# A change to a kernel

A Trainium2 kernel in raw Bass. Each change is traced through the code before it is run; then its result is given, and at the end why.

## The kernel

This version passes the check below. Parts that the changes do not touch are left out, as marked.

~~~python
import concourse.bass as bass
from concourse import mybir
from contextlib import ExitStack
FP = mybir.dt.float32
BF = mybir.dt.bfloat16
I32 = mybir.dt.int32
ALU = mybir.AluOpType
ACT = mybir.ActivationFunctionType
AX = mybir.AxisListType
N = 3125
E = 50000
D = 256
# ... lines 13 to 17 left out
P = 125
NT = N // P
EW = 256
NROW = -(-E // EW)
STEPS = NROW + NT - 1
Q = STEPS // 2
SLOTS = 2 * EW
U = 4
ITERS = STEPS // U
C = H * NR
# ... lines 28 to 35 stand in the diff
    def done(self, ins):
        self.n += 1
        ins.then_inc(self.sem, 1)
        self.eng.wait_ge(self.sem, self.at + self.n)
    def turn(self, i, each):
        self.at, self.n = i * each, 0
def sbuf(ctx, nc, name, shape, dt):
    return ctx.enter_context(nc.sbuf_tensor(name, shape, dt))
def semaphores(ctx, nc, prefix):
    made = []
    def sem(name):
        made.append(nc.alloc_semaphore(prefix + name))
        return made[-1]
    def give_back():
        nc.clear_and_free_semaphores(made)
        nc.all_engine_barrier()
    ctx.callback(give_back)
    return sem
class Persistent:
    def __init__(self, ctx, nc):
# ... lines 56 to 58 left out
        self.iota = sbuf(ctx, nc, "iota", [128, 2 * P], FP)
        self.ones = sbuf(ctx, nc, "ones", [128, 128], FP)
        self.eps = sbuf(ctx, nc, "eps", [128, 1], FP)
        self.tile_q = sbuf(ctx, nc, "tile_q", [1, STEPS], I32)
        self.tile_acc = sbuf(ctx, nc, "tile_acc", [1, STEPS], I32)
        self.idx0 = sbuf(ctx, nc, "idx0", [128, STEPS, 2], I32)
        self.idx1 = sbuf(ctx, nc, "idx1", [128, STEPS, 2], I32)
        self.dcol = sbuf(ctx, nc, "dcol", [128, STEPS, 2], FP)
        self.ecol = sbuf(ctx, nc, "ecol", [128, STEPS, 2], FP)
        self.same = sbuf(ctx, nc, "same", [Q, SLOTS], BF)
        self.same_b = sbuf(ctx, nc, "same_b", [Q, SLOTS], BF)
        self.next_b = sbuf(ctx, nc, "next_b", [Q, SLOTS], BF)
        self.next_in = sbuf(ctx, nc, "next_in", [Q, SLOTS], BF)
        self.next_out = sbuf(ctx, nc, "next_out", [Q, SLOTS], BF)
        self.pm = sbuf(ctx, nc, "pm", [Q, SLOTS], BF)
        self.sm = sbuf(ctx, nc, "sm", [Q, SLOTS], BF)
        self.pm_b = sbuf(ctx, nc, "pm_b", [Q, SLOTS], BF)
        self.sm_b = sbuf(ctx, nc, "sm_b", [Q, SLOTS], BF)
        self.etm = sbuf(ctx, nc, "etm", [Q, NR * SLOTS], BF)
        self.whole = sbuf(ctx, nc, "whole", [32, 4, Q], FP)
        self.Hn = sbuf(ctx, nc, "Hn", [P, NT, D], FP)
        self.X1 = sbuf(ctx, nc, "X1", [P, NT, D], FP)
        self.Qs = sbuf(ctx, nc, "Qs", [128, NT, 3, D], BF)
        self.acc = sbuf(ctx, nc, "acc", [P, NT, ACCW], FP)
        self.cnt = sbuf(ctx, nc, "cnt", [P, NT, NR], FP)
        dram = lambda name, shape, dt: nc.dram_tensor(name, shape, dt, kind="Internal").ap()
        self.edges = dram("edges", [NROW, 4, EW], I32)
        self.meta = dram("meta", [STEPS, 2, EW], BF)
        self.kv0 = dram("kv0", [N, 2 * D], FP)
        self.kv1 = dram("kv1", [N * NR, 2 * D], FP)
        self.vst = dram("vst", [STEPS, 128, 2, D], FP)
    def edge_tensors(self, ctx, nc, layer):
        self.S = sbuf(ctx, nc, f"S{layer}", [128, STEPS, 2, H], FP)
# ... lines 92 to 103 stand in the diff
        thr = sb("thr", [NT, 1], FP)
        start = sb("start", [NT, 1], FP)
        kio = sb("kio", [NT, STEPS], FP)
        M = sb("M", [NT, STEPS], FP)
        krow = sb("krow", [Q, 2], FP)
        jcol = sb("jcol", [Q, 2], FP)
        jP = sb("jP", [Q, 2], FP)
        jf = sb("jf", [1, STEPS], FP)
        rowi = sb("rowi", [Q, 2], I32)
        rowf = sb("rowf", [Q, 2], FP)
        ER = sb("ER", [Q, 2, 4, EW], I32)
        EF = sb("EF", [Q, 4, 2, EW], FP)
        dloc = sb("dloc", [Q, 2, EW], FP)
        valid = sb("valid", [Q, 2, EW], FP)
        key = sb("key", [Q, SLOTS], FP)
        se = sb("se", [Q, SLOTS], FP)
        ne = sb("ne", [Q, SLOTS], FP)
        metab = sb("metab", [Q, 2, 2, EW], BF)
        wcol = sb("wcol", [Q, 2], FP)
        wbc = sb("wbc", [Q, 2, 32], FP)
        psA = ps("psA", [128, 512])
        psB = ps("psB", [128, 512])
# ... lines 126 to 139 stand in the diff
        cols_in_ready = sem("cols_in_ready")
        cols_ready = sem("cols_ready")
        wbc_ready = sem("wbc_ready")
        whole_ready = sem("whole_ready")
        meta_ready = sem("meta_ready")
        meta_stored = sem("meta_stored")
        x_loaded = sem("x_loaded")
        pool_own = sem("pool_own")
# ... lines 148 to 154 stand in the diff
            t.done(nc.gpsimd.memset(g.ident[:, :], 0.0))
            t.done(nc.gpsimd.affine_select(out=g.ident[:, :], in_=g.ident[:, :], compare_op=ALU.not_equal, fill=1.0,
                                           base=1, pattern=[[-1, 132]], channel_multiplier=1))
            t.done(nc.gpsimd.iota(g.part[:, :], pattern=[[0, 1]], base=0, channel_multiplier=1,
                                  allow_small_or_imprecise_dtypes=True))
            t.done(nc.gpsimd.iota(g.iota[:, :], pattern=[[0, 2], [1, P]], base=0, channel_multiplier=0,
                                  allow_small_or_imprecise_dtypes=True))
            t.done(nc.gpsimd.iota(thr[:, :], pattern=[[0, 1]], base=0, channel_multiplier=P,
                                  allow_small_or_imprecise_dtypes=True))
            t.done(nc.gpsimd.iota(kio[:, :], pattern=[[1, STEPS]], base=0, channel_multiplier=0,
# ... lines 165 to 171 stand in the diff
                    out=ER[:, b, :, :].rearrange("q a e -> q (a e)"), out_offset=None,
                    in_=g.edges.rearrange("r a e -> r (a e)"),
# ... lines 174 to 190 stand in the diff
            sp.wait_ge(meta_stored, 32)
        @block.scalar
        def _(act):
            act.dma_start(g.X1[:, :, :], x.rearrange("(t p) d -> p t d", p=P)).then_inc(x_loaded, 16)
            act.wait_ge(x_loaded, 16)
        @block.tensor
        def _(pe):
            pe.wait_ge(last_ready, 1)
            nc.tensor.matmul(psA[:, 0:NROW], g.ones[0:1, :], last[0:1, :], start=True, stop=True).then_inc(last_bc, 1)
            pe.wait_ge(m_ready, 1)
            Mb = M[:, :].rearrange("n (q b) -> n b q", b=2)
            for b in range(2):
                nc.tensor.matmul(psB[0:Q, b:b + 1], Mb[:, b, :], g.ones[0:NT, 0:1], start=True, stop=True)
            nc.tensor.matmul(psC[:, 0:STEPS], g.ones[0:NT, :], M[:, :], start=True, stop=True).then_inc(j_ready, 1)
            pe.wait_ge(key_ready, 1)
            nc.tensor.matmul(psA[0:Q, 0:1], g.ident[0:Q, 0:Q], key[:, SLOTS - 1:SLOTS], start=True, stop=True)
# ... lines 207 to 209 left out
            for n, rows in enumerate((EF[:, 1], EF[:, 0], dloc, EF[:, 3])):
# ... lines 211 to 218 left out
                ins = nc.tensor.transpose(psB[0:32, 128 * n:128 * n + Q], wbc[:, n, :], g.eye(Q))
            ins.then_inc(whole_ready, 1)
        @block.vector
        def _(dve):
            t = Tally(dve, dve_own)
# ... lines 224 to 231 stand in the diff
            nc.vector.memset(ne[:, :], 0.0).then_inc(last_ready, 1)
            dve.wait_ge(const_ready, 1)
            dve.wait_ge(last_bc, 1)
            t.done(nc.vector.tensor_scalar(g.negpart[:, :], g.part[:, :], -1.0, None, ALU.mult))
            t.done(nc.vector.tensor_scalar(below[:, :], psA[0:NT, 0:NROW], thr[:, 0:1], None, ALU.is_lt))
            t.done(nc.vector.reduce_sum(start[:, :], below[:, :], axis=AX.X))
            t.done(nc.vector.tensor_tensor(start[:, :], start[:, :], g.part[0:NT, :], ALU.add))
# ... lines 239 to 241 left out
            t.done(nc.vector.tensor_tensor(rowf[:, :], krow[:, :], jcol[:, :], ALU.subtract))
            nc.vector.tensor_copy(rowi[:, :], rowf[:, :]).then_inc(rowi_ready, 1)
            t.done(nc.vector.tensor_scalar(jP[:, :], jcol[:, :], float(P), None, ALU.mult))
            t.done(nc.vector.tensor_scalar(jf[:, :], psC[0:1, 0:STEPS], -1.0, float(3 * D), ALU.add, ALU.mult))
            t.done(nc.vector.tensor_copy(g.tile_q[:, :], jf[:, :]))
            t.done(nc.vector.tensor_scalar(jf[:, :], psC[0:1, 0:STEPS], -1.0, float(ACCW), ALU.add, ALU.mult))
# ... lines 248 to 251 left out
            for b in range(2):
                t.done(nc.vector.tensor_scalar(dloc[:, b, :], EF[:, 0, b, :], jP[:, b:b + 1], None, ALU.subtract))
            t.done(nc.vector.tensor_scalar(valid[:, :, :], dloc[:, :, :], 0.0, None, ALU.is_ge))
            t.done(nc.vector.scalar_tensor_tensor(valid[:, :, :], dloc[:, :, :], float(P - 1), valid[:, :, :],
# ... lines 256 to 262 left out
            t.done(nc.vector.scalar_tensor_tensor(EF[:, 0, :, :], EF[:, 1, :, :], float(NR), EF[:, 3, :, :],
                                                  ALU.mult, ALU.add))
            nc.vector.memset(wbc[:, :, :], 0.0).then_inc(cols_in_ready, 1)
            for r in range(NR):
                er = EF[:, 3, :, :].rearrange("q b e -> q (b e)")
                t.done(nc.vector.tensor_scalar(g.etm[:, r * SLOTS:(r + 1) * SLOTS], er, float(r), None, ALU.is_equal))
            dve.wait_ge(key_shifted, 1)
            t.done(nc.vector.tensor_tensor(se[:, 1:SLOTS], key[:, 1:SLOTS], key[:, 0:SLOTS - 1], ALU.is_equal))
            t.done(nc.vector.tensor_tensor(se[:, 0:1], psA[0:Q, 0:1], key[:, 0:1], ALU.is_equal))
            t.done(nc.vector.tensor_copy(ne[:, 0:SLOTS - 1], se[:, 1:SLOTS]))
            t.done(nc.vector.tensor_copy(g.next_in[:, :], ne[:, :]))
            t.done(nc.vector.tensor_scalar(g.next_out[:, :], ne[:, :], -1.0, 1.0, ALU.mult, ALU.add))
            t.done(nc.vector.tensor_tensor(ne[:, SLOTS - 1:SLOTS], psA[0:Q, 1:2], key[:, SLOTS - 1:SLOTS], ALU.is_equal))
# ... lines 276 to 282 left out
            t.done(nc.vector.tensor_copy(wbc[:, 0, :], g.pm[:, SLOTS - 1:SLOTS].to_broadcast([Q, 32])))
            nc.vector.tensor_copy(wbc[:, 1, :], g.sm[:, 0:1].to_broadcast([Q, 32])).then_inc(wbc_ready, 1)
            dve.wait_ge(cols_ready, 1)
            for n, col in enumerate((g.idx0, g.idx1, g.dcol, g.ecol)):
                t.done(nc.vector.tensor_copy(col[:, :, :].rearrange("p (q b) f -> p b f q", b=2),
                                             psT[n][:, 0:4 * Q].rearrange("p (b f q) -> p b f q", b=2, f=2)))
            dve.wait_ge(whole_ready, 1)
# ... lines 290 to 309 stand in the diff
        sem = semaphores(ctx, nc, "")
        Wt = sb("p_W", [128, 2, 3, D], FP)
        bias = sb("p_bias", [P, 3 * D], FP)
        qe = sb("p_qe", [P, D], FP)
        stats = sb("p_stats", [P, NU, 6], FP)
# ... lines 315 to 321 left out
        rest = sb("p_rest", [P, NU, D], FP)
        psT = [ctx.enter_context(nc.psum_tensor(f"p_psT{s}", [128, 512], FP)) for s in range(2)]
        psM = [[ctx.enter_context(nc.psum_tensor(f"p_psM{s}{c}", [128, 512], FP)) for c in range(2)] for s in range(2)]
# ... lines 325 to 339 left out
        waited = sem("p_waited")
        query_ready = sem("p_query_ready")
        dve_own = sem("p_dve_own")
        block = ctx.enter_context(nc.Block())
# ... lines 344 to 347 left out
        def _(sp):
            for n, (W, b) in enumerate(((Wq, bq), (Wk, bk), (Wv, bv))):
                sp.dma_start(Wt[:, :, n, :], W.rearrange("(c k) n -> k c n", c=2)).then_inc(w_loaded, 16)
                sp.dma_start(bias[:, n * D:(n + 1) * D], row_bc(b, P)).then_inc(w_loaded, 16)
            sp.dma_start(qe[:, :], row_bc(query, P)).then_inc(w_loaded, 16)
            with sp.Fori(0, NIT) as i:
                for u in range(NU):
                    sp.wait_ge(qkv_ready, i * NU + u + 1)
                    sp.dma_start(kvt[:, bass.ds(i * NU + u, 1), :], qkv[:, u:u + 1, D:3 * D]).then_inc(kv_stored[u], 16)
            for u in range(NU):
                sp.wait_ge(kv_stored[u], 16 * NIT)
        @block.scalar
        def _(act):
# ... lines 361 to 366 left out
            def move(i, u, first):
# ... lines 368 to 371 left out
                nc.scalar.copy(flat(enhT[:, u, :, :]), psT[u % 2][:, 0:2 * P]).then_inc(enhT_ready, 1)
# ... lines 373 to 375 left out
                nc.scalar.copy(Q2[:, bass.ds(k * 3 * D + D, D)], rest[:, u, :]).then_inc(q2_ready, 1)
            def turn(i, first, last):
                if not last:
                    moments(i + 1)
                for u in range(NU):
                    if not last:
                        relu(i + 1, u)
                    move(i, u, first)
# ... lines 384 to 391 left out
        def _(pool):
            with pool.Fori(0, NIT) as i:
                for u in range(NU):
                    k = i * NU + u
                    pool.wait_ge(q1_ready, k + 1)
                    nc.gpsimd.tensor_tensor(rest[:, u, :], qkv[:, u, 0:D], Q2[:, bass.ds(k * 3 * D, D)],
                                            ALU.subtract).then_inc(rest_ready, 1)
                    pool.wait_ge(q2_ready, k + 1)
                    nc.gpsimd.tensor_tensor(Q2[:, bass.ds(k * 3 * D + 2 * D, D)], rest[:, u, :],
                                            Q2[:, bass.ds(k * 3 * D + D, D)], ALU.subtract).then_inc(q3_ready, 1)
        @block.vector
        def _(dve):
            t = Tally(dve, dve_own)
            LN = 2
            def moments(i):
# ... lines 407 to 410 left out
                dve.sem_inc(waited, 1)
# ... lines 412 to 416 left out
            def normalise(i, u, first):
# ... lines 418 to 420 left out
                nc.vector.tensor_scalar(norm[:, u, :], tile(X2, k, D), mv[:, u, 0:1], rstd[:, u:u + 1],
                                        ALU.subtract, ALU.mult).then_inc(norm_ready, 1)
# ... lines 423 to 437 left out
            def turn(i, first, last):
                if not last:
                    moments(i + 1)
                for u in range(NU):
                    if not last:
                        normalise(i + 1, u, False)
                    move(i, u, first)
# ... lines 445 to 455 left out
        def _(pe):
            pe.wait_ge(w_loaded, 16 * 7)
            def project(i, first):
                for u in range(NU):
                    k = i * NU + u
                    pe.wait_ge(enh_ready, k + 1)
                    if not first or u >= 2:
                        pe.wait_ge(enhT_ready, k - back(u) + 1)
# ... lines 464 to 468 left out
                    if not first or u >= 2:
                        pe.wait_ge(qkv_ready, k - back(u) + 1)
# ... lines 471 to 477 left out
def score_phase(nc, g, layer, table, rel_w):
    L = f"s{layer}_"
    with ExitStack() as ctx:
        sb = lambda name, shape, dt: sbuf(ctx, nc, L + name, shape, dt)
        sem = semaphores(ctx, nc, L)
# ... lines 483 to 498 left out
        waited = sem("waited")
# ... lines 500 to 508 left out
        dve_own = sem("dve_own")
        block = ctx.enter_context(nc.Block())
# ... lines 511 to 516 left out
        def _(pool):
            def gather(i, first):
                for u in range(U):
# ... lines 520 to 525 left out
                    pool.sem_inc(waited, 1)
                    for f in range(2):
                        nc.gpsimd.indirect_dma_start(
                            out=kv[:, u, f, :], out_offset=None, in_=table[:, :],
                            in_offset=bass.IndirectOffsetOnAxis(ap=idx[:, u, f:f + 1], axis=0)).then_inc(gathered[u], 16)
            loop(pool, ITERS, gather)
        @block.sync
        def _(sp):
# ... lines 534 to 549 left out
            for u in range(U):
                sp.wait_ge(v_stored[u], 16 * ITERS)
        @block.scalar
        def _(act):
            def one_hot(i, first):
                for u in range(U):
                    k = i * U + u
                    act.wait_ge(meta_loaded[u], 16 * (i + 1))
                    nc.scalar.activation(dist[:, u, :], mb[:, u, :], ACT.Abs, bias=g.negpart[0:P, :]) \
                        .then_inc(dist_ready, 1)
                    act.wait_ge(dist_ready, k + 1)
                    if not first:
                        act.wait_ge(query_ready, k - U + 1)
                    nc.scalar.activation(hot[:, u, :], dist[:, u, :], ACT.Relu, bias=g.ones[0:P, 0:1], scale=-1.0) \
                        .then_inc(hot_ready, 1)
            loop(act, ITERS, one_hot)
        @block.tensor
        def _(pe):
            if layer == 0:
                pe.wait_ge(rel_ready, 1)
            def look_up(i, first):
                for u in range(U):
                    k = i * U + u
                    base = pe.value_load(g.tile_q[0:1, bass.ds(k, 1)], min_val=0, max_val=(NT - 1) * 3 * D)
# ... lines 574 to 589 left out
        def _(dve):
# ... lines 591 to 601 left out
            def score(i, first):
                for u in range(U):
                    k = i * U + u
                    s = u % 2
                    keys = kv[:, u, :, 0:D]
# ... lines 607 to 617 left out
                    else:
                        nc.vector.tensor_tensor(p3, keys, q, ALU.mult).then_inc(prod_ready, 1)
# ... lines 620 to 624 left out
def softmax_phase(nc, g, layer, pri):
    L = f"m{layer}_"
    rels = NR if layer == 1 else 1
    with ExitStack() as ctx:
        sb = lambda name, shape, dt: sbuf(ctx, nc, L + name, shape, dt)
        sem = semaphores(ctx, nc, L)
        row = lambda h: slice(h * SLOTS, (h + 1) * SLOTS)
# ... lines 632 to 659 left out
        dve_own = sem("dve_own")
        block = ctx.enter_context(nc.Block())
        Sv = g.S[:, :, :, :].rearrange("p (q b) f h -> p h b f q", b=2)
        Wv = g.W[:, :, :, :].rearrange("p (q b) f h -> p h b f q", b=2)
        if layer == 1:
            @block.sync
            def _(sp):
                sp.dma_start(prib[:, :], pri.rearrange("r h -> (r h)").rearrange("(a c) -> a c", a=1)
                             .partition_broadcast(Q)).then_inc(pri_loaded, 16)
                sp.wait_ge(pri_loaded, 16)
        @block.tensor
        def _(pe):
# ... lines 672 to 677 left out
            for turn in range(2):
                pe.wait_ge(ends_ready, turn + 1)
# ... lines 680 to 682 left out
                pe.wait_ge(carry_ready, turn + 1)
# ... lines 684 to 695 left out
        def _(act):
            for h in range(H):
                act.wait_ge(shifted, h + 1)
                nc.scalar.activation(sc[:, row(h)], sel[:, row(h)], ACT.Exp).then_inc(exp_ready, 1)
            for h in range(H):
                act.wait_ge(w_turned, h + 1)
                nc.scalar.copy(Wv[:, h], psW[h % 2][:, 0:4 * Q].rearrange("p (b f q) -> p b f q", b=2, f=2)) \
                    .then_inc(w_moved, 1)
        @block.vector
        def _(dve):
            t = Tally(dve, dve_own)
            def reduce_rows(kind, first):
                least = -BIG if kind == "max" else 0.0
                def column(r, h, start):
# ... lines 710 to 791 left out
            for h in range(H):
                add_carries("max", h)
                nc.vector.tensor_tensor(sel[:, row(h)], sc[:, row(h)], sel[:, row(h)], ALU.subtract).then_inc(shifted, 1)
            dve.wait_ge(exp_ready, H)
            reduce_rows("sum", False)
            for h in range(H):
                add_carries("sum", h)
                t.done(nc.vector.reciprocal(sel[:, row(h)], sel[:, row(h)]))
                nc.vector.tensor_tensor(sc[:, row(h)], sc[:, row(h)], sel[:, row(h)], ALU.mult).then_inc(weights_ready, 1)
def aggregate_phase(nc, g, layer):
    L = f"a{layer}_"
    with ExitStack() as ctx:
        sb = lambda name, shape, dt: sbuf(ctx, nc, L + name, shape, dt)
        sem = semaphores(ctx, nc, L)
        width = ACCW if layer == 0 else D
# ... lines 807 to 820 left out
        block = ctx.enter_context(nc.Block())
# ... lines 822 to 825 left out
        iota = g.iota[:, :].rearrange("p (f n) -> p f n", f=2)
        @block.sync
        def _(sp):
            def load(i, first):
                for u in range(U):
                    k = i * U + u
                    if not first:
                        sp.wait_ge(wv_ready, k - U + 1)
                    sp.dma_start(v[:, u, :, :], vst[:, bass.ds(k, 1), :, :].rearrange("p k f d -> p (k f) d")) \
                        .then_inc(v_loaded[u], 16)
            loop(sp, ITERS, load)
        @block.gpsimd
        def _(pool):
            def distance(i, first):
                for u in range(U):
                    k = i * U + u
                    if not first:
                        pool.wait_ge(dist_ready, k - U + 1)
                    nc.gpsimd.tensor_tensor(diff[:, u, :, :], iota,
                                            dcol[:, bass.ds(k * 2, 2)].unsqueeze(2).to_broadcast([128, 2, P]),
                                            ALU.subtract).then_inc(diff_ready, 1)
            loop(pool, ITERS, distance)
        @block.scalar
        def _(act):
            def one_hot(i, first):
                for u in range(U):
                    k = i * U + u
                    act.wait_ge(diff_ready, k + 1)
                    if not first:
                        act.wait_ge(hot_ready, k - U + 1)
                    nc.scalar.activation(dist[:, u, :, :], diff[:, u, :, :], ACT.Abs).then_inc(dist_ready, 1)
                    act.wait_ge(dist_ready, k + 1)
                    if not first:
                        act.wait_ge(sum_ready, k - U + 1)
                    nc.scalar.activation(hot[:, u, :, :], dist[:, u, :, :], ACT.Relu, bias=g.ones[:, 0:1], scale=-1.0) \
                        .then_inc(hot_ready, 1)
            loop(act, ITERS, one_hot)
        @block.tensor
        def _(pe):
            def add_up(i, first):
                for u in range(U):
                    k = i * U + u
                    pe.wait_ge(hot_ready, k + 1)
                    pe.wait_ge(wv_ready, k + 1)
                    if not first or u >= 2:
                        pe.wait_ge(added, k - 1)
                    for f in range(2):
                        ins = nc.tensor.matmul(psA[u % 2][0:P, 0:width], hot[:, u, f, :], wv[:, u, f, 0:width],
                                               start=(f == 0), stop=(f == 1))
                    ins.then_inc(sum_ready, 1)
            loop(pe, ITERS, add_up)
        @block.vector
        def _(dve):
            nc.vector.memset(acc2, 0.0).then_inc(zeroed, 1)
            dve.wait_ge(zeroed, 1)
            def add(k, s, start):
                base = dve.value_load(g.tile_acc[0:1, bass.ds(k, 1)], min_val=0, max_val=(NT - 1) * ACCW)
# ... lines 883 to 885 left out
                nc.vector.tensor_tensor(acc2[:, bass.ds(base, width)], acc2[:, bass.ds(base, width)],
                                        psA[s][0:P, 0:width], ALU.add).then_inc(added, 1)
# ... lines 888 to 909 left out
        self.row = sbuf(ctx, nc, "type_row", [128, N], BF)
def layer0_output_phase(nc, g, ty, Wo, bo, gamma, beta, node_type):
    with ExitStack() as ctx:
        sb = lambda name, shape, dt: sbuf(ctx, nc, "o_" + name, shape, dt)
        sem = semaphores(ctx, nc, "o_")
# ... lines 915 to 946 left out
        waited = sem("waited")
        start_own = sem("start_own")
        dve_own = sem("dve_own")
        block = ctx.enter_context(nc.Block())
# ... lines 951 to 953 left out
        def _(sp):
            sp.dma_start(Wt[:, :, :], Wo.rearrange("(c k) n -> k c n", c=2)).then_inc(loaded, 16)
            for dst_, vec in ((bob, bo), (gab, gamma), (beb, beta)):
                sp.dma_start(dst_[:, :], row_bc(vec, P)).then_inc(loaded, 16)
            sp.dma_start(types, row_bc(node_type, 128)).then_inc(types_loaded, 16)
            def load(i, first):
                if not first:
                    sp.wait_ge(msg_ready, i * NU)
                sp.dma_start(v0[:, :, :], v0t[:, bass.ds(i * NU, NU), D:2 * D]).then_inc(v_loaded, 16)
            loop(sp, NIT, load)
        @block.gpsimd
        def _(pool):
            pool.wait_ge(loaded, 64)
            def add(i, first):
                for u in range(NU):
                    k = i * NU + u
                    if not first:
                        pool.wait_ge(y_ready, k - NU + 1)
                    nc.gpsimd.tensor_tensor(hb[:, u, :], tile(H2, k, D), bob[:, :], ALU.add).then_inc(hb_ready, 1)
                    if not first:
                        pool.wait_ge(x1_ready, k - NU + 1)
                    nc.gpsimd.tensor_tensor(xb[:, u, :], tile(X2, k, D), beb[:, :], ALU.add).then_inc(xb_ready, 1)
            loop(pool, NIT, add)
        @block.scalar
        def _(act):
            def turn(i, first):
                for u in range(NU):
# ... lines 981 to 984 left out
                    nc.scalar.copy(flat(msgT[:, u, :, :]), psT[u % 2][:, 0:2 * P]).then_inc(msgT_ready, 1)
# ... lines 986 to 994 left out
        def _(pe):
            pe.wait_ge(loaded, 64)
            def turn(i, first):
                for u in range(NU):
                    k = i * NU + u
                    pe.wait_ge(msg_ready, k + 1)
                    if not first or u >= 2:
                        pe.wait_ge(msgT_ready, k - back(u) + 1)
# ... lines 1003 to 1007 left out
                    if not first or u >= 2:
                        pe.wait_ge(y_ready, k - back(u) + 1)
# ... lines 1010 to 1015 left out
        def _(dve):
# ... lines 1017 to 1025 left out
            def statistics(i, n):
# ... lines 1027 to 1029 left out
                dve.sem_inc(waited, 1)
# ... lines 1031 to 1035 left out
            def turn(i, first):
# ... lines 1037 to 1052 left out
                dve.sem_inc(waited, 1)
# ... lines 1054 to 1064 left out
                dve.sem_inc(waited, 1)
                statistics(i, 1)
                for u in range(NU):
                    nc.vector.tensor_scalar(y[:, u, :], tile(X2, i * NU + u, D), mv[:, u, 0:1], rstd[:, u:u + 1],
                                            ALU.subtract, ALU.mult).then_inc(norm_ready, 1)
                t.done(nc.vector.memset(deg[:, 0:1], 0.0))
            loop(dve, NIT, turn)
def typed_project_phase(nc, g, ty, Wk, bk, Wq, bq, Wv, bv, rel_att, rel_msg):
    with ExitStack() as ctx:
        sb = lambda name, shape, dt: sbuf(ctx, nc, "t_" + name, shape, dt)
        sem = semaphores(ctx, nc, "t_")
        HALF = 3 * D // 2
        KC = D // 128
# ... lines 1078 to 1084 left out
        rest = sb("rest", [P, 2, D], FP)
# ... lines 1086 to 1107 left out
        block = ctx.enter_context(nc.Block())
# ... lines 1109 to 1121 left out
        def _(sp):
# ... lines 1123 to 1138 left out
            for u in range(NU):
                sp.wait_ge(stored[u], 16 * NIT)
        def table_slot_free(eng, i, u, first):
            if u >= 2:
                eng.wait_ge(stored[u - 2], 16 * (i + 1))
            elif not first:
                eng.wait_ge(stored[(u - back(u)) % NU], 16 * i)
        @block.gpsimd
        def _(pool):
            def stage(i, u, first):
                k = i * NU + u
                if not first or u >= 2:
                    pool.wait_ge(product_ready, k - back(u) + 1)
                nc.gpsimd.tensor_copy(types[:, u % 2, :], ty.hot[:, bass.ds(k * P, P)])
                nc.gpsimd.tensor_copy(hs[:, u % 2, :], tile(H2, k, D)).then_inc(hs_ready, 1)
            def body(i, first, last):
                for u in range(NU):
                    k = i * NU + u
                    if u < NU - 1:
                        stage(i, u + 1, first)
                    elif not last:
                        stage(i + 1, 0, False)
                    pool.wait_ge(q1_ready, k + 1)
                    nc.gpsimd.tensor_tensor(rest[:, u % 2, :], qkv[:, u % 2, 0:D], Q2[:, bass.ds(k * 3 * D, D)],
                                            ALU.subtract).then_inc(rest_ready, 1)
                    pool.wait_ge(q2_ready, k + 1)
                    nc.gpsimd.tensor_tensor(Q2[:, bass.ds(k * 3 * D + 2 * D, D)], rest[:, u % 2, :],
                                            Q2[:, bass.ds(k * 3 * D + D, D)], ALU.subtract).then_inc(q3_ready, 1)
# ... lines 1167 to 1169 left out
        def _(pe):
# ... lines 1171 to 1190 left out
            def body(i, first, last):
# ... lines 1192 to 1223 left out
        def _(dve):
            def mask(i, u, first):
                k = i * NU + u
                dve.wait_ge(hT_in_psum, k + 1)
                if not first or u >= 2:
                    dve.wait_ge(product_ready, k - back(u) + 1)
                row = ty.row[:, bass.ds(k * P, P)].unsqueeze(1).to_broadcast([128, KC, P])
# ... lines 1231 to 1241 left out
            def body(i, first, last):
                for u in range(NU):
# ... lines 1244 to 1253 left out
                    if not first or u >= 2:
                        dve.wait_ge(rel_in_psum, 8 * (k - back(u)) + 8)
# ... lines 1256 to 1260 left out
        def _(act):
# ... lines 1262 to 1267 left out
            def body(i, first, last):
                for u in range(NU):
                    k = i * NU + u
                    act.wait_ge(product_ready, k + 1)
                    if not first or u >= 2:
                        act.wait_ge(q3_ready, k - back(u) + 1)
                        act.wait_ge(kvT_in_psum, k - back(u) + 1)
# ... lines 1275 to 1284 left out
                    nc.scalar.copy(Q2[:, bass.ds(k * 3 * D + D, D)], rest[:, u % 2, :]).then_inc(q2_ready, 1)
            turns(act, body)
            related(NIT - 1, NU - 1, False)
def layer1_output_phase(nc, g, ty, Wa, ba, skip, ln_g, ln_b, out):
    with ExitStack() as ctx:
        sb = lambda name, shape, dt: sbuf(ctx, nc, "f_" + name, shape, dt)
        sem = semaphores(ctx, nc, "f_")
        KC = D // 128
# ... lines 1293 to 1340 left out
        waited = sem("waited")
        start_own = sem("start_own")
        dve_own = sem("dve_own")
        block = ctx.enter_context(nc.Block())
# ... lines 1345 to 1347 left out
        def _(sp):
            for n in range(NTY):
                sp.dma_start(Wt[:, :, n, :], Wa[n].rearrange("(c k) n -> k c n", c=KC)).then_inc(loaded, 16)
            sp.dma_start(bt[:, :], ba).then_inc(loaded, 16)
            sp.dma_start(gb[:, 0:D], ln_g).then_inc(loaded, 16)
            sp.dma_start(gb[:, D:2 * D], ln_b).then_inc(loaded, 16)
            sp.dma_start(gate[:, :], skip.rearrange("(n a) -> n a", a=1)).then_inc(loaded, 16)
            with sp.Fori(0, NIT) as i:
                sp.wait_ge(result_ready, i * NU + NU)
                sp.dma_start(outt[:, bass.ds(i * NU, NU), :], z[:, :, :]).then_inc(stored, 16)
            sp.wait_ge(stored, 16 * NIT)
        @block.gpsimd
        def _(pool):
            def turn(i, first):
                for u in range(NU):
                    k = i * NU + u
                    if not first:
                        pool.wait_ge(gb_in_psum, k - NU + 1)
                    nc.gpsimd.tensor_copy(types[:, u, :], ty.hot[:, bass.ds(k * P, P)]).then_inc(types_ready, 1)
            loop(pool, NIT, turn)
        @block.scalar
        def _(act):
            act.wait_ge(loaded, 16 * (NTY + 4))
            nc.scalar.activation(gate[:, :], gate[:, :], ACT.Exp, scale=-1.0).then_inc(skip_exp, 1)
            act.wait_ge(scalars_ready, 1)
            def turn(i, first):
                for u in range(NU):
                    k = i * NU + u
                    if not first:
                        act.wait_ge(aggT_in_psum, k - NU + 1)
                        act.wait_ge(y_ready, k - NU + 1)
                    nc.scalar.activation(agg[:, u, :], A2[:, bass.ds(k * ACCW, D)], ACT.Copy,
                                         scale=rn[:, bass.ds(k, 1)]).then_inc(agg_ready, 1)
                    nc.scalar.activation(hk[:, u, :], tile(H2, k, D), ACT.Copy, scale=keep[:, bass.ds(k, 1)]) \
                        .then_inc(hk_ready, 1)
                act.wait_ge(var_ready, i + 1)
                nc.scalar.activation(std[:, :], mv[:, :, 1], ACT.Sqrt, bias=g.eps[0:P, :]).then_inc(std_ready, 1)
            loop(act, NIT, turn)
        @block.tensor
        def _(pe):
# ... lines 1388 to 1391 left out
            def turn(i, first):
                for u in range(NU):
                    k = i * NU + u
                    pe.wait_ge(agg_ready, k + 1)
                    if not first or u >= 2:
                        pe.wait_ge(am_ready, k - back(u) + 1)
# ... lines 1398 to 1401 left out
                for u in range(NU):
                    k = i * NU + u
                    pe.wait_ge(am_ready, k + 1)
                    if not first or u >= 2:
                        pe.wait_ge(y_ready, k - back(u) + 1)
# ... lines 1407 to 1413 left out
                for u in range(NU):
                    k = i * NU + u
                    if not first or u >= 2:
                        pe.wait_ge(z_ready, k - back(u) + 1)
# ... lines 1418 to 1421 left out
        def _(dve):
# ... lines 1423 to 1436 left out
            def turn(i, first):
                t.turn(i, 3)
                for u in range(NU):
# ... lines 1440 to 1443 left out
                    row = ty.row[:, bass.ds(k * P, P)].unsqueeze(1).to_broadcast([128, KC, P])
# ... lines 1445 to 1461 left out
                dve.sem_inc(waited, 1)
# ... lines 1463 to 1465 left out
                dve.sem_inc(waited, 1)
# ... lines 1467 to 1471 left out
                for u in range(NU):
                    ins = nc.vector.tensor_scalar(y[:, u, :], y[:, u, :], mv[:, u, 0:1], rstd[:, u:u + 1],
                                                  ALU.subtract, ALU.mult)
# ... lines 1475 to 1484 left out
                    dve.wait_ge(hx_ready, k + 1)
                    nc.vector.scalar_tensor_tensor(z[:, u, :], z[:, u, :], has[:, bass.ds(k, 1)], hx[:, u, :],
                                                   ALU.mult, ALU.add).then_inc(result_ready, 1)
            loop(dve, NIT, turn)
def gnn(nc, x, src, dst, et6, et64, node_type, query, Wq0, bq0, Wk0, bk0, Wv0, bv0, rel_w, Wo, bo, gamma, beta,
# ... lines 1490 to 1496 stand in the diff
            score_phase(nc, g, 0, g.kv0, rel_w)
            softmax_phase(nc, g, 0, None)
            aggregate_phase(nc, g, 0)
        ty = Types(ctx, nc)
        layer0_output_phase(nc, g, ty, Wo, bo, gamma, beta, node_type)
        typed_project_phase(nc, g, ty, Wk1, bk1, Wq1, bq1, Wv1, bv1, rel_att, rel_msg)
        with ExitStack() as edges:
            g.edge_tensors(edges, nc, 1)
# ... lines 1505 to 1508 left out
_INS = ['x', 'src', 'dst', 'edge_type_6', 'edge_type_64', 'node_type_3', 'L0_gnn_query_emb', 'L0_gnn_Wq', 'L0_gnn_bq',
# ... lines 1510 to 1512 left out
def kernel(**inputs):
# ... lines 1514 to 1519 left out
    for name in _INS:
        a = _np.ascontiguousarray(inputs[name])
        arrays[f"in_{name}_dram"] = a
        args.append(nc.dram_tensor(f"in_{name}_dram", a.shape, _mybir.dt.from_np(a.dtype), kind="ExternalInput").ap())
# ... lines 1524 to 1527 left out
~~~

## The check

Each version is built for the chip and then run in the instruction-level simulator with its race detector on. The run must end, and the outputs must be finite and agree with the reference within bounds. A version can fail by a data race, a semaphore race, a deadlock, NaN or inf, wrong values, a read of memory that it has not written, or a refusal by the build. The simulator fills memory that was never written with NaN and refuses most reads of bytes that still belong to an earlier tile. The race detector takes semaphore waits and drains, with what follows from them, as order. Queue order serves between TensorE's matmuls and transposes, except in the row-tile case below; on another engine it does not order a compute instruction's write after an earlier compute instruction's read, whatever the distance. It also counts as data races, when nothing orders them, two engines on one PSUM bank and 32-partition quadrant, reads included; two matmuls from different row tiles of one tiling mode into one bank and quadrant; and two Pool instructions in which different Q7 cores both read or both write the same 16 partitions, the cores being counted from each operand's start partition. A wait on an engine's compute instruction covers its earlier compute instructions. Most reads of SBUF or PSUM bytes last written under another tensor's name are refused, padding included.

## Change 1, to the kernel above

~~~diff
--- before.py
+++ after.py
@@ -28,8 +28,8 @@
 ACCW = D + NR
 BIG = 1.0e30
 EPS = 1e-05
-FAR = 100000
-assert NT * P == N and STEPS % 2 == 0 and ITERS * U == STEPS and Q <= 128
+FAR = 4000
+assert FAR >= N + P and NT * P == N and STEPS % 2 == 0 and ITERS * U == STEPS and Q <= 128
 class Tally:
     def __init__(self, eng, sem):
         self.eng, self.sem, self.n, self.at = eng, sem, 0, 0
@@ -92,12 +92,196 @@
         self.W = sbuf(ctx, nc, f"W{layer}", [128, STEPS, 2, H], FP)
     def eye(self, n):
         return self.ident[0:n, 1:1 + n]
-def setup_phase(nc, g, x, src, dst, et6, et64):
+NU = 5
+NIT = NT // NU
+def back(u):
+    return {0: 1, 1: 3}.get(u, 2)
+def flat(ap):
+    return ap.rearrange("p a b -> p (a b)")
+def tile(t2d, t, width):
+    return t2d[:, bass.ds(t * width, width)]
+def loop(eng, count, body):
+    body(0, True)
+    with eng.Fori(1, count) as i:
+        body(i, False)
+def row_bc(vec, n):
+    return vec.rearrange("(a d) -> a d", a=1).partition_broadcast(n)
+def order_phase(nc, g, src, dst, et6, et64):
+    with ExitStack() as ctx:
+        sb = lambda name, shape, dt: sbuf(ctx, nc, "r_" + name, shape, dt)
+        sem = semaphores(ctx, nc, "r_")
+        W2 = 400
+        PE_ = E // W2
+        QF = NROW // 2
+        CROWS = 7
+        CH, CHUNKS = CROWS * EW, NROW // CROWS
+        GRID = 2048.0
+        JB = 4
+        assert PE_ * W2 == E and CHUNKS * CROWS == NROW and NROW % 2 == 0 and CH < GRID and FAR <= 4096
+        padi = sb("padi", [1, 2, EW], I32)
+        here = sb("here", [PE_, W2], I32)
+        after = sb("after", [PE_, W2], I32)
+        falls = sb("falls", [PE_, W2], FP)
+        fall = sb("fall", [PE_, 1], FP)
+        ones = sb("ones", [PE_, 1], FP)
+        unsorted = sb("unsorted", [1, 1], I32)
+        fields = sb("fields", [QF, 2, 4, EW], I32)
+        fieldsT = sb("fieldsT", [QF, 4, SLOTS], I32)
+        dstf = sb("dstf", [QF, SLOTS], FP)
+        chunk = sb("chunk", [QF, CROWS, EW], I32)
+        keys = sb("keys", [QF, CH], FP)
+        place = sb("place", [QF, CH], FP)
+        ahead = sb("ahead", [QF, SLOTS], FP)
+        thr = sb("thr", [QF, SLOTS], FP)
+        less = g.Qs[0:QF, :, :, :].rearrange("p t s d -> p (t s d)").bitcast(FP)[:, 0:JB * CH] \
+            .rearrange("p (j e) -> p j e", j=JB)
+        count = sb("count", [QF, JB], FP)
+        rank = sb("rank", [QF, SLOTS], FP)
+        row = sb("row", [QF, SLOTS], FP)
+        where = sb("where", [QF, 4, SLOTS], I32)
+        where1 = sb("where1", [QF, 4], I32)
+        value1 = sb("value1", [QF, 4], I32)
+        psF = ctx.enter_context(nc.psum_tensor("r_psF", [128, 512], FP))
+        pad_ready = sem("pad_ready")
+        after_padded = sem("after_padded")
+        dst_loaded = sem("dst_loaded")
+        edges_stored = sem("edges_stored")
+        fall_ready = sem("fall_ready")
+        falls_counted = sem("falls_counted")
+        flag_ready = sem("flag_ready")
+        fields_loaded = sem("fields_loaded")
+        chunk_loaded = sem("chunk_loaded")
+        places_ready = sem("places_ready")
+        chunk_used = sem("chunk_used")
+        where_ready = sem("where_ready")
+        picked = sem("picked")
+        scattered = sem("scattered")
+        waited = sem("waited")
+        dve_own = sem("dve_own")
+        turn_own = sem("turn_own")
+        rank_own = sem("rank_own")
+        end_own = sem("end_own")
+        block = ctx.enter_context(nc.Block())
+        full = NROW - 1
+        rest = E - full * EW
+        where2, fields2 = where[:, :, :], fields[:, :, :, :]
+        @block.sync
+        def _(sp):
+            sp.dma_start(here[:, :], dst.rearrange("(p w) -> p w", w=W2)).then_inc(dst_loaded, 16)
+            sp.dma_start(after[0:PE_ - 1, :], dst[1:1 + (PE_ - 1) * W2].rearrange("(p w) -> p w", w=W2)) \
+                .then_inc(dst_loaded, 16)
+            sp.wait_ge(after_padded, 1)
+            sp.dma_start(after[PE_ - 1:PE_, 0:W2 - 1], dst[1 + (PE_ - 1) * W2:E].rearrange("(p w) -> p w", p=1)) \
+                .then_inc(dst_loaded, 16)
+            for a, arr in enumerate((dst, src, et64, et6)):
+                sp.dma_start(g.edges[0:full, a, :], arr[0:full * EW].rearrange("(r e) -> r e", e=EW)).then_inc(edges_stored, 16)
+                sp.dma_start(g.edges[full:NROW, a, 0:rest], arr[full * EW:E].rearrange("(r e) -> r e", r=1)) \
+                    .then_inc(edges_stored, 16)
+            sp.wait_ge(pad_ready, 1)
+            sp.dma_start(g.edges[full:NROW, 0, rest:EW], padi[0:1, 0, rest:EW]).then_inc(edges_stored, 16)
+            sp.dma_start(g.edges[full:NROW, 1:3, rest:EW],
+                         padi[0:1, 1:2, rest:EW].to_broadcast([1, 2, EW - rest])).then_inc(edges_stored, 16)
+            sp.dma_start(g.edges[full:NROW, 3, rest:EW], padi[0:1, 1, rest:EW]).then_inc(edges_stored, 16)
+            sp.wait_ge(edges_stored, 16 * 11)
+            sp.wait_ge(flag_ready, 1)
+            sort = sp.value_load(unsorted[0:1, 0:1], min_val=0, max_val=1)
+            with sp.If(sort > 0):
+                sp.dma_start(fields[:, :, :, :], g.edges.rearrange("(q b) a e -> q b a e", b=2)).then_inc(fields_loaded, 16)
+                def load(c, first):
+                    if not first:
+                        sp.wait_ge(chunk_used, c)
+                    sp.dma_start(chunk[:, :, :], g.edges[bass.ds(c * CROWS, CROWS), 0, :].partition_broadcast(QF)) \
+                        .then_inc(chunk_loaded, 16)
+                loop(sp, CHUNKS, load)
+        @block.tensor
+        def _(pe):
+            pe.wait_ge(fall_ready, 1)
+            nc.tensor.matmul(psF[0:1, 0:1], fall[:, :], ones[:, :], start=True, stop=True).then_inc(falls_counted, 1)
+        @block.gpsimd
+        def _(pool):
+            pool.wait_ge(flag_ready, 1)
+            sort = pool.value_load(unsorted[0:1, 0:1], min_val=0, max_val=1)
+            with pool.If(sort > 0):
+                nc.gpsimd.iota(place[:, :], pattern=[[1, CH]], base=0, channel_multiplier=0,
+                               allow_small_or_imprecise_dtypes=True)
+                nc.gpsimd.iota(ahead[:, :], pattern=[[1, SLOTS]], base=0, channel_multiplier=SLOTS,
+                               allow_small_or_imprecise_dtypes=True).then_inc(places_ready, 1)
+                pool.wait_ge(where_ready, 1)
+                def scatter(j, first):
+                    if not first:
+                        pool.wait_ge(scattered, 64 * j)
+                    nc.gpsimd.tensor_copy(where1[:, :], where2[:, :, bass.ds(j, 1)].rearrange("q a e -> q (a e)")) \
+                        .then_inc(picked, 1)
+                    nc.gpsimd.tensor_copy(value1[:, :], column(j)).then_inc(picked, 1)
+                    pool.wait_ge(picked, 2 * j + 2)
+                    pool.sem_inc(waited, 1)
+                    for a in range(4):
+                        nc.gpsimd.indirect_dma_start(
+                            out=g.edges.rearrange("r a (e o) -> (r a e) o", o=1),
+                            out_offset=bass.IndirectOffsetOnAxis(ap=where1[:, a:a + 1], axis=0),
+                            in_=value1[:, a:a + 1], in_offset=None).then_inc(scattered, 16)
+                def column(j):
+                    return fieldsT[:, :, bass.ds(j, 1)].rearrange("q a e -> q (a e)")
+                loop(pool, SLOTS, scatter)
+                pool.wait_ge(scattered, 64 * SLOTS)
+        @block.vector
+        def _(dve):
+            t = Tally(dve, dve_own)
+            t.done(nc.vector.memset(after[:, :], FAR))
+            nc.vector.memset(ones[:, :], 1.0).then_inc(after_padded, 1)
+            t.done(nc.vector.memset(padi[:, 0, :], FAR))
+            nc.vector.memset(padi[:, 1, :], 0).then_inc(pad_ready, 1)
+            dve.wait_ge(dst_loaded, 48)
+            t.done(nc.vector.tensor_tensor(falls[:, :], here[:, :], after[:, :], ALU.is_gt))
+            nc.vector.reduce_sum(fall[:, :], falls[:, :], axis=AX.X).then_inc(fall_ready, 1)
+            dve.wait_ge(falls_counted, 1)
+            nc.vector.tensor_scalar(unsorted[:, :], psF[0:1, 0:1], 1.0, None, ALU.min).then_inc(flag_ready, 1)
+            dve.wait_ge(flag_ready, 1)
+            sort = dve.value_load(unsorted[0:1, 0:1], min_val=0, max_val=1)
+            with dve.If(sort > 0):
+                dve.wait_ge(fields_loaded, 16)
+                dve.wait_ge(places_ready, 1)
+                e = Tally(dve, end_own)
+                for b in range(2):
+                    ins = nc.vector.tensor_copy(fieldsT[:, :, b * EW:(b + 1) * EW], fields2[:, b, :, :])
+                e.done(ins)
+                e.done(nc.vector.tensor_copy(dstf[:, :], fieldsT[:, 0, :]))
+                e.done(nc.vector.tensor_scalar(place[:, :], place[:, :], 1.0 / GRID, None, ALU.mult))
+                e.done(nc.vector.memset(rank[:, :], 0.0))
+                def turn(c, first):
+                    m = Tally(dve, turn_own)
+                    m.turn(c, 5)
+                    dve.wait_ge(chunk_loaded, 16 * c + 16)
+                    nc.vector.tensor_tensor(keys[:, :], chunk[:, :, :].rearrange("q r e -> q (r e)"), place[:, :],
+                                            ALU.add).then_inc(chunk_used, 1)
+                    m.done(nc.vector.tensor_scalar(thr[:, :], ahead[:, :], 0.0, float(CH), ALU.max, ALU.min))
+                    m.done(nc.vector.tensor_scalar(thr[:, :], thr[:, :], 1.0 / GRID, None, ALU.mult))
+                    m.done(nc.vector.tensor_tensor(thr[:, :], thr[:, :], dstf[:, :], ALU.add))
+                    m.done(nc.vector.tensor_scalar(ahead[:, :], ahead[:, :], -float(CH), None, ALU.add))
+                    dve.wait_ge(chunk_used, c + 1)
+                    dve.sem_inc(turn_own, 1)
+                    m.n += 1
+                    with dve.Fori(0, SLOTS // JB) as j:
+                        r = Tally(dve, rank_own)
+                        r.turn(c * (SLOTS // JB) + j, 3)
+                        r.done(nc.vector.tensor_tensor(
+                            less[:, :, :], keys[:, :].unsqueeze(1).to_broadcast([QF, JB, CH]),
+                            thr[:, bass.ds(j * JB, JB)].unsqueeze(2).to_broadcast([QF, JB, CH]), ALU.is_lt))
+                        r.done(nc.vector.reduce_sum(count[:, :], less[:, :, :], axis=AX.X))
+                        r.done(nc.vector.tensor_tensor(rank[:, bass.ds(j * JB, JB)], rank[:, bass.ds(j * JB, JB)],
+                                                       count[:, :], ALU.add))
+                loop(dve, CHUNKS, turn)
+                e.done(nc.vector.tensor_scalar(row[:, :], rank[:, :], -(EW - 1) / 2, 1.0 / EW, ALU.add, ALU.mult))
+                e.done(nc.vector.tensor_scalar(row[:, :], row[:, :], 1.5 * 2 ** 23, 1.5 * 2 ** 23, ALU.add, ALU.subtract))
+                e.done(nc.vector.scalar_tensor_tensor(rank[:, :], row[:, :], 3.0 * EW, rank[:, :], ALU.mult, ALU.add))
+                for a in range(4):
+                    e.done(nc.vector.tensor_scalar(where[:, a, :], rank[:, :], float(a * EW), None, ALU.add))
+                dve.sem_inc(where_ready, 1)
+def setup_phase(nc, g, x):
     with ExitStack() as ctx:
         sb = lambda name, shape, dt: sbuf(ctx, nc, name, shape, dt)
         ps = lambda name, shape: ctx.enter_context(nc.psum_tensor(name, shape, FP))
         sem = semaphores(ctx, nc, "e_")
-        padi = sb("padi", [1, 2, EW], I32)
         lasti = sb("lasti", [1, NROW], I32)
         last = sb("last", [1, NROW], FP)
         below = sb("below", [NT, NROW], FP)
@@ -126,14 +310,12 @@
         psC = ps("psC", [128, 512])
         psT = [ps(f"psT{n}", [128, 512]) for n in range(4)]
         const_ready = sem("const_ready")
-        pad_ready = sem("pad_ready")
         last_loaded = sem("last_loaded")
         last_ready = sem("last_ready")
         last_bc = sem("last_bc")
         m_ready = sem("m_ready")
         j_ready = sem("j_ready")
         rowi_ready = sem("rowi_ready")
-        edges_stored = sem("edges_stored")
         rows_loaded = [sem("rows_loaded0"), sem("rows_loaded1")]
         key_ready = sem("key_ready")
         key_shifted = sem("key_shifted")
@@ -148,7 +330,6 @@
         dve_own = sem("dve_own")
         block = ctx.enter_context(nc.Block())
         full = NROW - 1
-        rest = E - full * EW
         @block.gpsimd
         def _(pool):
             t = Tally(pool, pool_own)
@@ -165,7 +346,6 @@
                                   allow_small_or_imprecise_dtypes=True))
             nc.gpsimd.iota(krow[:, :], pattern=[[1, 2]], base=0, channel_multiplier=2,
                            allow_small_or_imprecise_dtypes=True).then_inc(const_ready, 1)
-            pool.wait_ge(edges_stored, 16 * 11)
             for b in range(2):
                 pool.wait_ge(rowi_ready, 1)
                 nc.gpsimd.indirect_dma_start(
@@ -174,17 +354,8 @@
                     in_offset=bass.IndirectOffsetOnAxis(ap=rowi[:, b:b + 1], axis=0)).then_inc(rows_loaded[b], 16)
         @block.sync
         def _(sp):
-            sp.dma_start(lasti[0:1, 0:full], dst[0:full * EW].rearrange("(a r e) -> a r e", a=1, e=EW)[:, :, EW - 1],
+            sp.dma_start(lasti[0:1, 0:full], g.edges[0:full, 0, EW - 1:EW].rearrange("r a -> a r"),
                          allow_slow_non_contiguous=True).then_inc(last_loaded, 16)
-            for a, arr in enumerate((dst, src, et64, et6)):
-                sp.dma_start(g.edges[0:full, a, :], arr[0:full * EW].rearrange("(r e) -> r e", e=EW)).then_inc(edges_stored, 16)
-                sp.dma_start(g.edges[full:NROW, a, 0:rest], arr[full * EW:E].rearrange("(r e) -> r e", r=1)) \
-                    .then_inc(edges_stored, 16)
-            sp.wait_ge(pad_ready, 1)
-            sp.dma_start(g.edges[full:NROW, 0, rest:EW], padi[0:1, 0, rest:EW]).then_inc(edges_stored, 16)
-            sp.dma_start(g.edges[full:NROW, 1:3, rest:EW],
-                         padi[0:1, 1:2, rest:EW].to_broadcast([1, 2, EW - rest])).then_inc(edges_stored, 16)
-            sp.dma_start(g.edges[full:NROW, 3, rest:EW], padi[0:1, 1, rest:EW]).then_inc(edges_stored, 16)
             sp.wait_ge(meta_ready, 1)
             for b in range(2):
                 sp.dma_start(g.meta.rearrange("(q b) a e -> b q a e", b=2)[b], metab[:, b, :, :]).then_inc(meta_stored, 16)
@@ -224,8 +395,6 @@
             t.done(nc.vector.memset(g.ones[:, :], 1.0))
             t.done(nc.vector.memset(g.eps[:, :], EPS))
             t.done(nc.vector.memset(g.acc[:, :, :], 0.0))
-            t.done(nc.vector.memset(padi[:, 0, :], FAR))
-            nc.vector.memset(padi[:, 1, :], 0).then_inc(pad_ready, 1)
             t.done(nc.vector.memset(last[:, :], float(FAR)))
             dve.wait_ge(last_loaded, 16)
             t.done(nc.vector.tensor_copy(last[0:1, 0:full], lasti[0:1, 0:full]))
@@ -290,20 +459,6 @@
             whole = psB[0:32, 0:256].rearrange("p (n q) -> p n q", n=2)[:, :, 0:Q]
             t.done(nc.vector.tensor_copy(g.whole[:, 0:2, :], whole))
             t.done(nc.vector.tensor_scalar(g.whole[:, 2:4, :], whole, BIG, -BIG, ALU.mult, ALU.add))
-NU = 5
-NIT = NT // NU
-def back(u):
-    return {0: 1, 1: 3}.get(u, 2)
-def flat(ap):
-    return ap.rearrange("p a b -> p (a b)")
-def tile(t2d, t, width):
-    return t2d[:, bass.ds(t * width, width)]
-def loop(eng, count, body):
-    body(0, True)
-    with eng.Fori(1, count) as i:
-        body(i, False)
-def row_bc(vec, n):
-    return vec.rearrange("(a d) -> a d", a=1).partition_broadcast(n)
 def project_phase(nc, g, query, Wq, bq, Wk, bk, Wv, bv):
     with ExitStack() as ctx:
         sb = lambda name, shape, dt: sbuf(ctx, nc, name, shape, dt)
@@ -1490,7 +1645,8 @@
         Wk1, bk1, Wq1, bq1, Wv1, bv1, Wa, ba, rel_pri, rel_att, rel_msg, skip, ln_g, ln_b, out):
     with ExitStack() as ctx:
         g = Persistent(ctx, nc)
-        setup_phase(nc, g, x, src, dst, et6, et64)
+        order_phase(nc, g, src, dst, et6, et64)
+        setup_phase(nc, g, x)
         project_phase(nc, g, query, Wq0, bq0, Wk0, bk0, Wv0, bv0)
         with ExitStack() as edges:
             g.edge_tensors(edges, nc, 0)
~~~

### Trace

1. The diff, hunk by hunk.
- Constants: `FAR` goes from 100000 to 4000, with a new assert.
- Helpers `NU` to `row_bc` move up unchanged. `order_phase` is added: about twenty `r_` SBUF tensors, one PSUM bank `psF`, `less` as a view of `g.Qs`, about twenty semaphores, and `If` blocks on SP, Pool and DVE.
- `setup_phase`: loses `padi`, the `edges_stored` and `pad_ready` semaphores, the edge DMAs, the Pool wait and the padding memsets. `lasti` is now read from `g.edges`.
- `gnn`: calls `order_phase` and then `setup_phase(nc, g, x)`.

2. Numbers. NROW = ceil(50000/256) = 196, STEPS = 220, Q = 110, QF = 98, CHUNKS = 28, CH = 1792 < 2048, PE_ = 125, and 125*400 = 50000. full = 195 and rest = 50000 - 49920 = 80. FAR >= 3125 + 125 = 3250 holds, as does FAR <= 4096. A padded edge against the largest jP of 24*125 = 3000 gives dloc = 1000, still beyond 124. Closed by `assert FAR >= N + P`.

3. Does SBUF still fit? Persistent bytes per partition:
- Hn and X1: 51200. Qs: 25*3*256*2 = 38400.
- acc: 25*262*4 = 26200 and cnt: 600, if NR is 6, whose defining line is left out.
- Four index/column tensors: 7040. Nine SLOTS masks: 9216. etm: 6144.
- whole 1760, tile_q and tile_acc 1760, iota 1000, ones 512, ident about 528.
- Sum: 144360.

The new phase:
- here, after, falls: 4800. padi: 2048.
- fields, fieldsT, where: 24576.
- chunk, keys, place: 21504.
- dstf, ahead, thr, rank, row: 10240.
- Sum: 63168, with some tens of bytes of small tensors.

The total is about 207528 plus a few hundred bytes at most for the small ones, against about 208 KiB. The margin is near 5 KiB, so it fits on these figures. `less` needs 4*1792*4 = 28672 bytes inside the 38400 of Qs, and the bytes stay under the Qs name.

4. First buffers: `after`. SP issues, as its second instruction,
`sp.dma_start(after[0:PE_ - 1, :], dst[1:1 + (PE_ - 1) * W2]...)`,
and only afterwards `sp.wait_ge(after_padded, 1)`. DVE's first instruction is
`t.done(nc.vector.memset(after[:, :], FAR))`,
which covers all 125 rows, 0..123 included. `after_padded` is raised by the following memset of `ones`.

Question: does anything order the memset before the DMA into rows 0..123? SP has waited on nothing inside the block when it issues that DMA; `dst_loaded` is incremented by it, not waited on. In the other direction, DVE's first wait outside its own Tally is `dve.wait_ge(dst_loaded, 48)`, which comes after the memset. So neither precedes the other. Both write the 1600 bytes of `after` in partitions 0..123. The Trainium skill's architecture page states that engines run in parallel and synchronise only through semaphores, and its SBUF page puts DMA and engine accesses on separate ports, so no port lock orders them either. A memset of 400 elements will usually end before the DMA's roughly 2 us, but that is timing and not order.

Could a barrier on entry to the block help? It would place both accesses after it and still not separate them. This is an unordered write against write, present on every run whatever the data.

5. The last row. `after[PE_ - 1:PE_, 0:W2 - 1]` gets dst[49601:50000], 399 elements, after `after_padded`, so that DMA is ordered; element 399 keeps FAR. The first DMA alone stands on the wrong side of the wait.

6. Are the semaphores of the flag sound? `dst_loaded` reaches 48 from three DMAs and is awaited only at the full 48. `fall_ready`, `falls_counted` and `flag_ready` each have one increment. DVE reads psF after the matmul's own increment. `unsorted` is written once and loaded by SP, Pool and DVE, each behind `flag_ready`. Closed.

7. Edge table. Eight copies in the loop plus three padding DMAs make 11, and `sp.wait_ge(edges_stored, 16 * 11)` agrees. The padding DMAs sit behind `pad_ready`, raised after both padi memsets, the first waited on through its Tally. Their destinations, columns 80..255 of row 195, are disjoint from columns 0..79.

8. The branch when sort is 1. Chunk c: load c waits for `chunk_used >= c`, and DVE waits 16*c + 16. keys is rewritten at chunk c+1 only after the last `r.done` of chunk c. Per turn there are four `m.done` and one `sem_inc`, matching each = 5: at c = 0 values 1..5, at c = 1 6..10, at c = 27 136..140. rank_own takes 3*128 = 384 per chunk, matching `r.turn(c * 128 + j, 3)`.

The place iota is waited on through `places_ready`, since a wait on ahead's iota covers the earlier one. The scatter: trip j waits 64*j before where1 and value1 are overwritten, and the last wait is 64*512. `picked` reaches 2*j + 2. The chunk and field loads have landed before `where_ready`, so scattering back into `g.edges` conflicts with no live read. Keys are an integer below 4097 plus a multiple of 1/2048: 12 or 13 bits and 11 fraction bits fit fp32's 24.

9. Setup's removed wait. Pool's `edges_stored` wait went with its increments. The new reads of `g.edges` for lasti and the row gathers come after order_phase, whose SP waits for all 11 stores and whose Pool waits for the scatters; `give_back` then runs `nc.all_engine_barrier()`. `lasti` has [1, 195] on both sides. Closed by that barrier.

10. Weighing. Space is close but fits on the sums that can be formed. The single fault found is step 4: the DMA into rows 0..123 of `after` and the DVE memset of the whole tensor have no order, and this happens at the start of the kernel, before any branch on the data. The expected first failure is a data race on `r_after`, reported even if the values would come out right.

Verdict before the run: it fails with a data race (chance of passing: 4 in 100).

### Result

The version failed with a data race.

~~~text
RaceCondition: Single-core race (core 0)
WRITE(r_after) without proper synchronization with prior op WRITE(r_after) which is DVE instruction #1, but this WRITE is only synchronized with DVE instructions through #0. The current op is SDMA packets on HWDGE queue of SP (qSPDynamicHW) engines 0,1,2,3 (#1 on engine 0).
Prior Instruction I-176 : DVE Memset out=[dt.int32@r_after_set:[[400, 125], [1, 400]]] mode=Const constant=4000  update:S[r_dve_own]++1
Current Instruction I-53 :  SP DMACopy out=[dt.int32@r_after_set:[[400, 124], [1, 400]]] in=[dt.int32@in_dst_dram_set+1:[[400, 124], [1, 400]]] queue=qSPDynamicHW mode=Copy oob_is_err=True cce_op=AluOpType.bypass single_packet=False ant_dge_precooked=True  update:S[r_dst_loaded]+=16
~~~

## Trying a fix

Step 4 found it: the unordered writes to `r_after` are I-176, DVE's 125-row `memset` with 4000, and I-53, SP's 124-row DMA from `in_dst_dram_set+1`. The message finds the DMA ordered behind DVE only through #0, the memset being #1. SP must await `after_padded` first.

~~~diff
--- before.py
+++ after.py
@@ -169,7 +169,7 @@
         def _(sp):
             sp.dma_start(here[:, :], dst.rearrange("(p w) -> p w", w=W2)).then_inc(dst_loaded, 16)
+            sp.wait_ge(after_padded, 1)
             sp.dma_start(after[0:PE_ - 1, :], dst[1:1 + (PE_ - 1) * W2].rearrange("(p w) -> p w", w=W2)) \
                 .then_inc(dst_loaded, 16)
-            sp.wait_ge(after_padded, 1)
             sp.dma_start(after[PE_ - 1:PE_, 0:W2 - 1], dst[1 + (PE_ - 1) * W2:E].rearrange("(p w) -> p w", p=1)) \
                 .then_inc(dst_loaded, 16)
~~~

Both DMAs into `after` now follow the increment on the `ones` memset, which covers the earlier `after` memset too. DVE raises it before waiting on `dst_loaded`, so no cycle arises. The counts 48 and 1 and the space stay the same, and `here` needs no wait. The remaining risk is a fault that the early stop hid, mainly in the `sort > 0` branch with its dynamic scatters, or in left-out lines; the printed waits there balance. Chance of passing: 86 in 100.

The patched version passed the check.

The run confirms that waiting for `after_padded` before the load of rows 0 to 123 cures the race and that no further fault shows on the paths this input takes; the patched version was not run on a chip. The wait also puts that load behind the memset of `ones`, which it does not need, because the increment hangs on that memset; beyond this it adds only the missing order. Whether the input entered the `sort > 0` branch is not shown. The printed padding DMAs already wait for `pad_ready` and need no mending.

## Why change 1 failed

The rule that decides the case, that engines run in parallel and only semaphores order them, is in the Trainium skill's architecture page. Before the change there was no `after`; the edge padding from `padi` stood behind `pad_ready`. A chip is exposed too: if the memset lands late, `after` holds 4000 in place of loaded values, `is_gt` misses falls, and unsorted edges could pass as sorted. A memset that ends first does no harm; not run.

The trace in hindsight. Step 4 decided it: it quoted the early DMA and the memset of all 125 rows, and found no wait in either direction. Step 5 rightly placed only the row 124 load behind the wait.

Recounts agree: 11 edge stores, 5 per turn, 384 per chunk, `picked` to 2*j + 2, and the space sums 144360 and 63168. The space total of step 3 rests on NR and other left-out lines ("if NR is 6"); the patched version, which changes no size, settles that it fits, and bears out steps 6 to 9 for the paths the check's input takes. Whether that input takes the branch of step 8 is not shown.

To carry over. When a memset pads a whole tensor and DMAs then overwrite parts of it, check that the wait on the memset stands before the first of those DMAs on the issuing queue, not just before the one that touches the padded edge.
